# A change to a kernel

A Trainium2 kernel in raw Bass. Each change is traced through the code before it is run; then its result is given, and at the end why.

## The inputs

From the reference program:

~~~python
kernel_name = 'mk_vit_tower_d2_tok_img1024_r4_b76f5e'
~~~

The reference program's inputs, by name, type and shape:

~~~text
x: float32 [64, 3, 96, 96]
L0_tok_W_lin: float32 [256, 768]
L0_tok_b_lin: float32 [256]
L0_tok_class_token: float32 [1, 1, 256]
L0_tok_position_embeddings: float32 [1, 37, 256]
L0_attn_W_up: float32 [256, 256]
L0_attn_b_up: float32 [256]
L0_attn_conv_w: float32 [128, 3]
L0_attn_conv_b: float32 [128]
L0_attn_W_delta: float32 [128, 128]
L0_attn_b_delta: float32 [128]
L0_attn_W_B: float32 [128, 64]
L0_attn_b_B: float32 [64]
L0_attn_W_C: float32 [128, 64]
L0_attn_b_C: float32 [64]
L0_attn_A_log: float32 [128, 64]
L0_attn_D_skip: float32 [128]
L0_attn_W_down: float32 [128, 256]
L0_attn_b_down: float32 [256]
L0_ffn_gate_weight: float32 [8, 256]
L0_ffn_gate_bias: float32 [8]
L0_ffn_up_weights: float32 [8, 128, 256]
L0_ffn_down_weights: float32 [8, 256, 128]
L0_ffn_shared_up_weight: float32 [512, 256]
L0_ffn_shared_down_weight: float32 [256, 512]
L1_attn_W_dq: float32 [256, 64]
L1_attn_W_uq: float32 [64, 256]
L1_attn_W_dkv: float32 [256, 64]
L1_attn_W_uk: float32 [64, 256]
L1_attn_W_uv: float32 [64, 256]
L1_attn_W_o: float32 [256, 256]
L1_ffn_Wr: float32 [256, 8]
L1_ffn_br: float32 [8]
L1_ffn_W1: float32 [8, 256, 512]
L1_ffn_b1: float32 [8, 512]
L1_ffn_W2: float32 [8, 512, 256]
L1_ffn_b2: float32 [8, 256]
~~~

## The kernel

This version passes the check below. Parts that the changes do not touch are left out, as marked.

~~~python
from contextlib import ExitStack
import concourse.bass as bass
from concourse import mybir
P = 128
NI, L = 64, 37
NP = L - 1
T = NI * L
IC = 8
CH = IC * L
NCH = NI // IC
D, HALVES = 256, 2
FK = 6
N = 64
NQ = 4
QI = NI // NQ
QT = QI * L
PAIRS = NI // 2
# ... lines 18 to 20 left out
BLK = 4
NBLK = (L - 1) // BLK
SLOTS = 2 * BLK
# ... lines 24 to 26 left out
THALF = (L + 1) // 2
# ... lines 28 to 36 left out
HEADS, DK = 16, 16
# ... lines 38 to 43 left out
ST = T // P + E8
assert ST % 4 == 2 and ST * P >= (T + E8 * (P - 1)) // P * P
ROW = 2 * D + 2
NR = 5
NOBODY = 1 << 30
F32, BF16, I32 = mybir.dt.float32, mybir.dt.bfloat16, mybir.dt.int32
# ... lines 50 to 52 left out
ds = bass.ds
# ... lines 54 to 58 left out
         ("before", P), ("not_first", E8 * TT), ("tile_ends", TT), ("one8", E8), ("slot_tile", ST),
# ... lines 60 to 75 left out
def bc(ap, axis, n):
    ap = ap.unsqueeze(axis)
    shape = list(ap.shape)
    shape[axis] = n
    return ap.broadcast_to(shape)
def build(nc, small, dense, patches, w_lin, a_rows, up0, dn0, w1, w2, b1, b2, gates_dram, slots,
          rows_dram, delta_dram, h_dram, gate_dram, out):
    with ExitStack() as ctx:
        def sb(name, shape, dt=F32):
            return ctx.enter_context(nc.sbuf_tensor(name, shape, dt))
        def sem(name):
            return ctx.enter_context(nc.semaphore(name))
        RING = SLOTS * STEP
        REST = 16608
        mem = sb("mem", [P, RING + REST])
        AREA = 30720
        def at(off, words, dt=F32):
            v = mem[:, off:off + words]
            return v if dt == F32 else v.bitcast(dt)
        def home(off, words, dt=F32):
            assert off + words <= REST
# ... lines 97 to 103 stand in the diff
        gbc = gflat.rearrange("p (a e t) -> p a e t", a=2, e=E8)
        sq = home(14336, 2 * HALVES * CH).rearrange("p (j k t) -> p j k t", j=2, k=HALVES)
        rstd = home(15520, 2 * CH).rearrange("p (j t) -> p j t", j=2)
        wd = at(29952, NDENSE)
# ... lines 108 to 121 left out
        def carve(words, dt=F32):
            v = area[:, a_off[0]:a_off[0] + words]
# ... lines 124 to 149 stand in the diff
        delta_in = [home(4096 + n * 1024, 1024, BF16).rearrange("p (g t) -> p g t", g=P // 8) for n in range(2)]
        dx_in = [home(6144 + n * 1280, 1024, BF16).rearrange("p (m x n) -> p m x n", m=GROUPS, x=4)
# ... lines 152 to 162 stand in the diff
        sright1 = at(18752, T)
        a_off[0] = 0
        up0s = carve(2 * 1536).rearrange("p (k n) -> p k n", k=2)
        dn0s = carve(12 * D).rearrange("p (j n) -> p j n", j=12)
# ... lines 167 to 212 left out
        ps = ctx.enter_context(nc.psum_tensor("ps", [P, 8, 512], F32))
        def S(name):
            o, w = AT[name]
            return sm[:, o:o + w]
        def W(name):
            o, w = WAT[name]
            return wd[:, o:o + w]
# ... lines 220 to 233 left out
        LN = {n: sem(f"ln_{n}") for n in ("mean", "centered", "squared", "var", "logvar", "rstd", "normed")}
        LN_FROM = {"scan": 0, "moe0": NCH, "attn": 2 * NCH, "moe1": 3 * NCH}
        up_ps, up_left, up_right = sem("up_ps"), sem("up_left"), sem("up_right")
# ... lines 237 to 243 stand in the diff
        h_out, gate_out, kept_back = sem("h_out"), sem("gate_out"), sem("kept_back")
# ... lines 245 to 265 left out
        empty_set, empty_out, bias_in = sem("empty_set"), sem("empty_out"), sem("bias_in")
# ... lines 267 to 334 left out
        def act_rstd(act, s, c, j, bank):
            act.wait_ge(LN["var"], LN_FROM[s] + c + 1)
            act.wait_ge(LN["normed"], LN_FROM[s] + c + 1)
            nc.scalar.activation(rstd[:, j, :], ps[:, bank, 0:CH], ACT.Ln,
                                 bias=S("eps")).then_inc(LN["logvar"], 1)
            act.wait_ge(LN["logvar"], LN_FROM[s] + c + 3)
            nc.scalar.activation(rstd[:, j, :], rstd[:, j, :], ACT.Exp,
                                 scale=-0.5).then_inc(LN["rstd"], 1)
# ... lines 343 to 348 left out
        def dve_scale(dve, s, c, j):
            dve.wait_ge(LN["rstd"], LN_FROM[s] + c + 1)
            dve.wait_ge(LN["centered"], LN_FROM[s] + c + 3)
            nc.vector.tensor_tensor(xn[:, :, ds(c * CH, CH)], xn[:, :, ds(c * CH, CH)],
                                    bc(rstd[:, j, :], 1, HALVES),
                                    ALU.mult).then_inc(LN["normed"], 1)
        def staged(eng, step, lag):
            first = lag + lag % 2
            for k in range(first):
                step(k, k % 2, lambda d: k >= d)
            with eng.Fori(first // 2, NCH // 2) as i:
                for j in range(2):
# ... lines 361 to 366 stand in the diff
            cols = logit_cols(c)
            n = CH + (TP - T if isinstance(c, int) and c == NCH - 1 else 0)
            pe.wait_ge(LN["normed"], LN_FROM[ln] + c + 3)
# ... lines 370 to 448 left out
            def step(c, cj, on):
                if not on(0):
                    return
                n = pieces(c, nt)
                for j in range(n + 2):
                    if on(1) and j == 5:
                        norm_mean(c - 1)
                    if on(1) and j == 8:
                        pe_var(pe, ln, c - 1, 1 - cj, 0)
                    if j < n:
                        g, b = piece(c, j, nt)
                        pe.wait_ge(s["relu"], g + 1)
                        pe_up(up_w, j * P, ds(c * CH, CH), 5 + b).then_inc(s["up"], 1)
                    if j == 0:
                        pe.wait_ge(s["h"], c + 1)
                    if j >= 2:
                        g, b = piece(c, j - 2, nt)
                        pe.wait_ge(s["hid"], g + 4)
                        for m in range(HALVES):
                            mm = nc.tensor.matmul(ps[:, 1 + 2 * cj + m, 0:CH],
                                                  dn_w[:, j - 2, m * P:(m + 1) * P], hid2[:, b, :],
                                                  start=(j == 2 and n == nt), stop=(j == n + 1),
                                                  skip_group_check=True)
                mm.then_inc(s["down"], 1)
# ... lines 473 to 479 left out
            def step(c, cj, on):
                if not on(0):
                    return
                n = pieces(c, nt)
                for j in range(n):
                    g, b = piece(c, j, nt)
                    act.wait_ge(s["up"], g + 1)
                    act.wait_ge(s["hid"], g + 1)
                    nc.scalar.activation(hid[:, b, :], ps[:, 5 + b, 0:CH],
                                         ACT.Relu).then_inc(s["relu"], 1)
                    if on(1) and j == 6:
                        act_square(act, ln, c - 1, 1 - cj)
                if on(1):
                    act_rstd(act, ln, c - 1, 1 - cj, 0)
# ... lines 494 to 497 left out
            def step(c, cj, on):
                if not on(0):
                    dve_center(dve, ln, c - 1, 0)
                    dve_scale(dve, ln, c - 1, 1 - cj)
                    return
                gates_in = s["gates_in0" if cj == 0 else "gates_in1"]
                start = isinstance(c, int) and c == 0
                if start:
                    dve.wait_ge(s["gates_first"], 16)
                else:
                    dve.wait_ge(gates_in, (c - cj) * 8 + 16)
                for j in range(pieces(c, nt)):
                    if start and j == EF:
                        dve.wait_ge(gates_in, 16)
                    g, b = piece(c, j, nt)
                    dve.wait_ge(s["relu"], g + 4)
                    a = hid[:, b, :]
                    if j < E8:
                        nc.vector.tensor_tensor(hid3[:, b, :], a, gbc[:, cj, j, :],
                                                ALU.mult).then_inc(s["gate1"], 1)
                        dve.wait_ge(s["gate1"], c * E8 + j + 1)
                        factor = hid3[:, b, :]
                    else:
                        factor = a
                    nc.vector.tensor_tensor(hid2[:, b, :], a, factor, ALU.mult).then_inc(s["hid"], 1)
                    if on(1) and j == 5:
                        dve_center(dve, ln, c - 1, 0)
                if on(1):
                    dve_scale(dve, ln, c - 1, 1 - cj)
                dve.wait_ge(s["down"], c + 1)
                cs = ds(c * CH, CH)
                nc.vector.tensor_tensor(hF[:, :, cs], hF[:, :, cs], ps[:, 1 + 2 * cj:3 + 2 * cj, 0:CH],
                                        ALU.add).then_inc(s["h"], 1)
# ... lines 531 to 557 left out
        def paired(buf, c0, n):
            i, q = c0 // PAIRS, c0 % PAIRS
            return buf.rearrange("p (q i l) -> p i q l", i=2, l=L)[:, i, q:q + n, :]
        def images(buf, c0, n):
            return buf.rearrange("p (i l) -> p i l", l=L)[:, c0:c0 + n, :]
# ... lines 563 to 581 left out
        def ring_bank(at_):
# ... lines 583 to 588 stand in the diff
        def _(sp):
            for h in range(2):
                ks = slice(h * FK // 2, (h + 1) * FK // 2)
                sp.dma_start(wl[:, ks, :], w_lin[:, ks, :]).then_inc(lin_in[h], 16)
                sp.dma_start(xin[:, 0, ks, :], patches[0, :, ks, :]).then_inc(
# ... lines 594 to 602 left out
            sp.dma_start(a_abs, a_rows).then_inc(a_in, 16)
# ... lines 604 to 611 stand in the diff
            sp.dma_start(gate_dram[:, 0, :], sright).then_inc(gate_out, 16)
            sp.wait_ge(x_ready, NCH)
            sp.dma_start(gate_dram[:, 1, :], xs).then_inc(gate_out, 16)
            def store_rows(which, r, parts, piece_of):
                _, _, t0, t1 = RANGES[r]
# ... lines 617 to 624 left out
            def store_dx(r):
                store_rows(0, r, dx_part, lambda rows, k0, k1: rows[:, 0:k1 - k0, :])
            def store_delta(r):
                l0, l1, _, _ = RANGES[r]
                for i in range(2):
                    for k0, k1 in TOP_TERMS:
                        sp.dma_start(delta_dram[:, k0:k1, i, l0 * PAIRS:l1 * PAIRS],
                                     delta_part[:, 0:k1 - k0, i, l0:l1, :].rearrange("p k l q -> p k (l q)")
                                     ).then_inc(delta_out, 16)
# ... lines 634 to 640 left out
            def load_inject(t):
# ... lines 642 to 647 left out
                for x in range(8):
# ... lines 649 to 673 stand in the diff
                load_inject(t)
# ... lines 675 to 688 left out
            sp.wait_ge(read_ps, 2 * L)
# ... lines 690 to 699 stand in the diff
            sp.dma_start(b1r, b1.partition_broadcast(P)).then_inc(bias_in, 16)
# ... lines 701 to 713 left out
            for u in range(-2, 0):
                load_rows(ST // 4, u)
        @block.gpsimd
# ... lines 717 to 724 stand in the diff
            nc.gpsimd.tensor_copy(a_part[0], a_abs).then_inc(a_step, 1)
            pool.wait_ge(a_step, 1)
            nc.gpsimd.tensor_tensor(a_abs, a_abs, a_part[0], ALU.subtract).then_inc(a_step, 1)
            pool.wait_ge(a_step, 2)
            nc.gpsimd.tensor_copy(a_part[1], a_abs).then_inc(a_step, 1)
            pool.wait_ge(a_step, 3)
            nc.gpsimd.tensor_tensor(a_abs, a_abs, a_part[1], ALU.subtract).then_inc(a_step, 1)
# ... lines 732 to 742 left out
            for e in range(4):
                for i in range(2):
                    nc.gpsimd.tensor_scalar(a_stat[:, :, e, i * N:(i + 1) * N],
                                            a_term.rearrange("p (g n) -> p g n", g=P // 8),
                                            S("own_row")[:, 2 * e + i:2 * e + i + 1], None,
                                            ALU.mult).then_inc(a_ready, 1)
            pool.wait_ge(up_ps, NCH)
# ... lines 750 to 770 stand in the diff
                    pool.wait_ge(read_ps, 2 * (t - SLOTS + 1))
                for i in range(2):
                    for r in range(2):
                        w0 = (y_block(t)[1] * 2 + r) * 8
                        nc.gpsimd.tensor_scalar(
                            c_win4[:, t % SLOTS * 2 + r, :, w0:w0 + 8].rearrange(
                                "p j (x i) -> p j x i", i=2)[:, :, :, i],
                            c_all[:, r * 16:r * 16 + 16, t].rearrange("p (j x) -> p j x", j=4),
                            S("c_half")[:, i:i + 1], None, ALU.mult).then_inc(window, 1)
# ... lines 780 to 785 stand in the diff
                for cj in range(2):
                    c = i * 2 + cj
                    pool.wait_ge(k_copied, c + 1)
                    for p in range(4):
                        pool.wait_ge(scores_ps, c * 4 + p + 1)
                        for a in range(2):
                            for im in range(2):
                                t0 = (2 * p + im) * L
# ... lines 794 to 817 left out
        def _(pe):
            ln = "scan"
            def pe_embed(k, j, on):
                def products(m, start=False):
                    for f in range(FK):
# ... lines 823 to 828 left out
                        mm = nc.tensor.matmul(ps[:, 2 * j + m, 0:IC * NP],
                                              wl[:, f, m * P:(m + 1) * P], xin[:, j, f, :],
                                              start=(f == 0), stop=(f == FK - 1))
                    return mm
                if on(0):
# ... lines 834 to 840 stand in the diff
                    pe.wait_ge(consts_set, 2)
# ... lines 842 to 850 stand in the diff
                    pe.wait_ge(LN["normed"], LN_FROM[ln] + c + 3)
                    pe.wait_ge(up_right, c + 1)
                    for m in range(2):
                        for f in range(HALVES):
                            mm = nc.tensor.matmul(ps[:, 6 + m, 0:CH], w_up[:, f, m * P:(m + 1) * P],
                                                  xn[:, f, ds(c * CH, CH)],
# ... lines 857 to 875 stand in the diff
            pe.wait_ge(up_right, NCH + 1)
            for t in range(2 * THALF):
                th, half = t // 2, t % 2
                mm = nc.tensor.matmul(ps[64 * half:64 * half + 64, 4 + th // 8, th % 8 * N:th % 8 * N + N],
# ... lines 880 to 888 stand in the diff
                                      dx3[:, :, min(t, L - 1)], ident, start=True, stop=True)
# ... lines 890 to 916 left out
            def read_state(t, r):
                yb, tp = y_block(t)
# ... lines 919 to 931 left out
            def turn_y(yb):
                at_ = RING_AT["y", yb]
                pe.wait_ge(y_evicted, yb + 1)
                pe.wait_ge(taken, at_ - DECAY_BANKS + 1)
                for x in range(4):
                    mm = nc.tensor.matmul(ps[:, ring_bank(at_), 0:P], y_rows[yb % 2][:, x * P:(x + 1) * P],
                                          S("turn")[:, x * P:(x + 1) * P], start=(x == 0), stop=(x == 3))
                mm.then_inc(made, 1)
            pe.wait_ge(a_ready, 8)
# ... lines 941 to 947 stand in the diff
                                              delta_in[0][64 * r:64 * r + 64, g, :], start=True, stop=True)
# ... lines 949 to 956 stand in the diff
                        inject(t, m)
# ... lines 958 to 1149 left out
            nc.tensor.matmul(ps[:, 1, 0:TT * E8], S("before"), onehot, start=True, stop=True)
# ... lines 1151 to 1212 left out
        def _(act):
# ... lines 1214 to 1216 left out
            act.sem_inc(LN["logvar"], 2)
# ... lines 1218 to 1221 left out
            def act_embed(k, j, on):
                if on(1):
                    act_square(act, ln, k - 1, 1 - j)
                if on(2):
                    c = k - 2
                    act.wait_ge(up_ps, c + 1)
                    nc.scalar.activation(leftp[:, ds(c * IC, IC), 2:L + 2],
                                         ps[:, 6, 0:CH].rearrange("p (i l) -> p i l", i=IC),
# ... lines 1230 to 1290 stand in the diff
                nc.scalar.activation(decay_slots[b % 2][:, :, 4 * k:4 * k + 4],
                                     ps[:, ring_bank(at_), :].rearrange("p (e t) -> p t e", e=4),
                                     ACT.Exp).then_inc(taken, 1)
            def evict_rows(yb):
                act.wait_ge(read_ps, 4 * yb + 2)
                if yb >= 2:
                    act.wait_ge(made, RING_AT["y", yb - 2] + 1)
                nc.scalar.activation(y_rows[yb % 2], ps[:, Y_BANK, :], ACT.Copy).then_inc(y_evicted, 1)
# ... lines 1299 to 1304 stand in the diff
                                     ACT.Copy).then_inc(taken, 1)
            def copy_grown(t, m):
                for half in range(2):
                    act.wait_ge(grown, 4 * t + m - 1 + half + 1)
                    quad = 2 * m + half
# ... lines 1310 to 1318 stand in the diff
                for m in range(GROUPS):
# ... lines 1320 to 1325 left out
                    for b, k in quads_made(t, m) if t < L else []:
                        if k == 0:
                            act.wait_ge(read_ps, 2 * (BLK * (b - 1) + 1))
                            act.wait_ge(multed, 2 * (BLK * (b - 1) + 1))
                            act.wait_ge(seeded, 4 * (BLK * (b - 1) + 1))
# ... lines 1331 to 1336 stand in the diff
            def act_down(k, j, on):
# ... lines 1338 to 1358 left out
            def act_queries(c, cj):
                act.wait_ge(q_ps, c + 1)
                nc.scalar.activation(qT[cj], ps[:, 6:8, 0:CH], ACT.Copy,
                                     scale=DK ** -0.5).then_inc(q_copied, 1)
# ... lines 1363 to 1451 left out
        def _(dve):
# ... lines 1453 to 1459 left out
            for m in range(HALVES):
# ... lines 1461 to 1463 left out
                nc.vector.tensor_tensor(posb[:, m, 0:1], pos[:, 0:1], S("cls")[:, m:m + 1],
                                        ALU.add).then_inc(pos_ready, 1)
# ... lines 1466 to 1469 left out
            dve.sem_inc(embedded, 4)
            ln = "scan"
            dve.sem_inc(LN["centered"], 2)
# ... lines 1473 to 1478 stand in the diff
                    dve.wait_ge(embedded_ps, k + 1)
                    for m in range(HALVES):
# ... lines 1481 to 1488 stand in the diff
                    dve.wait_ge(up_left, c + 1)
                    nc.vector.tensor_scalar(cv[:, images, :], leftp[:, images, 0:L], w[:, 0:1],
                                            S("conv_b"), ALU.mult, ALU.add).then_inc(conv_step, 1)
                    for s_ in (1, 2):
                        dve.wait_ge(conv_step, c * 3 + s_)
# ... lines 1494 to 1544 stand in the diff
                if m == 0 and (t - 1) % BLK == 0:
# ... lines 1546 to 1549 left out
                nc.vector.tensor_tensor(now[:, gs], now[:, gs], before[:, gs], ALU.mult).then_inc(multed, 1)
# ... lines 1551 to 1573 left out
            for c in range(NCH):
                cs = slice(c * CH, (c + 1) * CH)
# ... lines 1576 to 1583 left out
            def dve_down(k, j, on):
                if on(0):
                    cs = ds(k * CH, CH)
# ... lines 1587 to 1805 left out
    jj, half, r, own_x, i = np.unravel_index(row, (4, 2, 2, 4, 2))
# ... lines 1807 to 1863 left out
    slots = nc.dram_tensor("slots", (ST * P, ROW), F32, kind="Internal").ap()
# ... lines 1865 to 1870 left out
    got = run_bass_kernel_spmd(nc, [arrays], core_ids=[0]).results[0]["out_h"]
    return got.reshape(NI, L, D)
~~~

## The check

Each version is built for the chip and then run in the instruction-level simulator with its race detector on. The run must end, and the outputs must be finite and agree with the reference within bounds. A version can fail by a data race, a semaphore race, a deadlock, NaN or inf, wrong values, a read of memory that it has not written, or a refusal by the build. The simulator fills memory that was never written with NaN and refuses most reads of bytes that still belong to an earlier tile. The race detector takes semaphore waits and drains, with what follows from them, as order. Queue order serves between TensorE's matmuls and transposes, except in the row-tile case below; on another engine it does not order a compute instruction's write after an earlier compute instruction's read, whatever the distance. It also counts as data races, when nothing orders them, two engines on one PSUM bank and 32-partition quadrant, reads included; two matmuls from different row tiles of one tiling mode into one bank and quadrant; and two Pool instructions in which different Q7 cores both read or both write the same 16 partitions, the cores being counted from each operand's start partition. A wait on an engine's compute instruction covers its earlier compute instructions. Most reads of SBUF or PSUM bytes last written under another tensor's name are refused, padding included.

## Change 1, to the kernel above

~~~diff
--- before.py
+++ after.py
@@ -97,7 +97,7 @@
             return at(RING + off, words, dt)
         hT = home(0, HALVES * T).rearrange("p (a i l) -> p a i l", a=HALVES, i=NI)
         hF = hT.rearrange("p a i l -> p a (i l)")
-        hT0 = at(16704, HALVES * T).rearrange("p (a i l) -> p a i l", a=HALVES, i=NI)
+        hT0 = at(16416, HALVES * T).rearrange("p (a i l) -> p a i l", a=HALVES, i=NI)
         hF0 = hT0.rearrange("p a i l -> p a (i l)")
         xn = home(4736, HALVES * TP).rearrange("p (a t) -> p a t", a=HALVES)
         gflat = home(9600, 2 * E8 * CH)
@@ -124,26 +124,28 @@
             a_off[0] += words
             assert a_off[0] <= AREA, a_off[0]
             return v if dt == F32 else v.bitcast(dt)
-        xin = at(21440, 2 * FK * IC * NP).rearrange("p (j k n) -> p j k n", j=2, k=FK)
-        wl = at(24896, FK * D).rearrange("p (k d) -> p k d", k=FK)
-        empty = at(27552, ROW)
+        xin = at(24704, 2 * FK * IC * NP).rearrange("p (j k n) -> p j k n", j=2, k=FK)
+        wl = at(28160, FK * D).rearrange("p (k d) -> p k d", k=FK)
+        empty = at(29504, ROW)
         leftp = at(0, NI * (L + 2)).rearrange("p (i l) -> p i l", i=NI)
         cv = at(2496, T).rearrange("p (i l) -> p i l", i=NI)
         cvF = cv.rearrange("p i l -> p (i l)")
         sright = at(4864, T)
         xs = at(7232, T)
-        dz = at(9600, T)
-        dx = dz
+        dx = at(9600, T)
         delta = at(11968, T)
-        a_abs = at(9600, P // 8 * N)
-        a_part = [at(10624 + k * P // 16 * N, P // 16 * N, BF16) for k in range(3)]
-        a_term = at(12160, P // 16 * N, BF16)
-        b_rest = at(0, THALF * P).rearrange("p (t n) -> p t n", t=THALF)
-        dx_rest = at(2432, THALF * P).rearrange("p (t n) -> p t n", t=THALF)
-        delta_rest = at(14336, T).rearrange("p (i l q) -> p i l q", i=2, l=L)
-        dx_part = at(16704, 3 * THALF * P // 2, BF16).rearrange("p (k t n) -> p k t n", k=3, t=THALF)
-        b_part = at(20352, 3 * THALF * P // 2, BF16).rearrange("p (k t n) -> p k t n", k=3, t=THALF)
-        delta_part = at(24000, 3 * T // 2, BF16).rearrange("p (k i l q) -> p k i l q", k=3, i=2, l=L)
+        a_abs = home(11168, P // 8 * N)
+        a_part = [home(12192 + k * P // 16 * N, P // 16 * N, BF16) for k in range(3)]
+        a_term = home(13728, P // 16 * N, BF16)
+        sig = at(14336, 4 * CH).rearrange("p (w j t) -> p w j t", w=2, j=2)
+        z_now = at(15520, 2 * CH).rearrange("p (j t) -> p j t", j=2)
+        cut_now = at(16112, CH).rearrange("p (l q) -> p l q", l=L)
+        dx_rest = [home(15584 + n * 512, 512).rearrange("p (t n) -> p t n", t=4) for n in range(2)]
+        dx_part = at(16416, 3 * THALF * P // 2, BF16).rearrange("p (k t n) -> p k t n", k=3, t=THALF)
+        b_part = at(24704, 3 * THALF * P // 2, BF16).rearrange("p (k t n) -> p k t n", k=3, t=THALF)
+        b_rest = [at(0, 4 * P).rearrange("p (t n) -> p t n", t=4),
+                  home(11168, (THALF - 4) * P).rearrange("p (t n) -> p t n", t=THALF - 4)]
+        delta_part = at(21152, 3 * T // 2, BF16).rearrange("p (k i l q) -> p k i l q", k=3, i=2, l=L)
         slot = [at(n * STEP, STEP) for n in range(SLOTS)]
         decay_slots = [at(n * BLK * STEP, BLK * STEP).rearrange("p (t d) -> p t d", d=P) for n in range(2)]
         a_stat = home(0, 4096, BF16).rearrange("p (g e n) -> p g e n", g=P // 8, e=4)
@@ -152,11 +154,11 @@
                  for n in range(INJ)]
         b_in = [home(6144 + n * 1280 + 1024, 256, BF16).rearrange("p (m n) -> p m n", m=GROUPS)
                 for n in range(INJ)]
-        yF = home(9984, T)
+        yF = home(11168, T)
         y3 = yF.rearrange("p (i l) -> p i l", i=NI)
-        c_win = home(12352, SLOTS * 256)
+        c_win = home(13536, SLOTS * 256)
         c_win4 = c_win.rearrange("p (s j w) -> p s j w", s=2 * SLOTS, j=4)
-        c_all = home(14400, PAIRS * L).rearrange("p (q l) -> p q l", q=PAIRS)
+        c_all = home(9984, PAIRS * L).rearrange("p (q l) -> p q l", q=PAIRS)
         y_rows = [home(15584 + n * 512, 512) for n in range(2)]
         gated = yF
         xs1 = at(16384, T)
@@ -237,7 +239,7 @@
         conv_step, x_ready = sem("conv_step"), sem("x_ready")
         zc_ps, z_copied, c_copied = sem("zc_ps"), sem("z_copied"), sem("c_copied")
         soft_step, delta_ready, dx_ready = sem("soft_step"), sem("delta_ready"), sem("dx_ready")
-        right_ready, soft_abs = sem("right_ready"), sem("soft_abs")
+        right_ready, soft_abs, sig_step = sem("right_ready"), sem("soft_abs"), sem("sig_step")
         a_in, a_exp, a_step, a_ready = sem("a_in"), sem("a_exp"), sem("a_step"), sem("a_ready")
         b_ps, b_biased, b_split = sem("b_ps"), sem("b_biased"), sem("b_split")
         dx_ps, piece_copied, piece_cut = sem("dx_ps"), sem("piece_copied"), sem("piece_cut")
@@ -361,6 +363,10 @@
                     step(i * 2 + j, j, lambda d: True)
             for k in range(NCH, NCH + lag):
                 step(k, k % 2, lambda d: k - d < NCH)
+        LAG = 7
+        def chunks_in_step(step):
+            for k in range(NCH + LAG):
+                step(k, k % 2, lambda d: 0 <= k - d < NCH)
         def logit_cols(c):
             return ds(c * CH, CH + (TP - T if isinstance(c, int) and c == NCH - 1 else 0))
         def pe_logits(pe, s, ln, c, bank, w):
@@ -583,6 +589,9 @@
             return at_ % DECAY_BANKS
         def block_taken(b):
             return RING_AT[b, QUADS - 1] + 1
+        CUTS, DX_CUTS = 2 * NCH, 10
+        def pair_rows(c):
+            return c * IC // PAIRS, slice(c * IC % PAIRS, c * IC % PAIRS + IC)
         RANGES = ((0, 9, 0, 4), (9, L, 4, THALF))
         DX_BANKS = (0, 1, 2, 3, 7)
         @block.sync
@@ -604,8 +613,6 @@
             with sp.Fori(1, NCH // 2) as i:
                 for j in range(2):
                     load_patches(i * 2 + j, j)
-            sp.wait_ge(empty_set, 2)
-            sp.dma_start(slots.rearrange("(t p) w -> p t w", p=P), bc(empty, 1, ST)).then_inc(empty_out, 16)
             sp.wait_ge(embedded, 4 + 2 * NCH)
             sp.dma_start(h_dram, hF0).then_inc(h_out, 16)
             sp.wait_ge(right_ready, NCH)
@@ -649,25 +656,24 @@
                     rows = slice(16 * x, 16 * x + 16)
                     sp.dma_start(dx_in[n][rows, :, x % 4, :], dx_rows[rows]).then_inc(inject_in[n], 16)
                 sp.dma_start(b_in[n], b_rows).then_inc(inject_in[n], 16)
+            sp.wait_ge(piece_cut, CUTS)
+            store_delta(0)
             sp.wait_ge(b_split, 4)
             store_b(0)
-            sp.wait_ge(piece_cut, 3)
-            store_delta(0)
             sp.wait_ge(zeros_set, 4)
             sp.wait_ge(delta_out, 16 * 6)
             load_delta(0)
-            sp.wait_ge(piece_cut, 8)
+            sp.wait_ge(piece_cut, CUTS + 2)
             store_dx(0)
             load_delta(1)
             sp.wait_ge(factors_out, 16 * 12)
             for t in range(INJ):
                 load_inject(t)
-            sp.wait_ge(piece_cut, 6)
             store_delta(1)
+            sp.wait_ge(piece_cut, CUTS + DX_CUTS)
+            store_dx(1)
             sp.wait_ge(b_split, 8)
             store_b(1)
-            sp.wait_ge(piece_cut, 16)
-            store_dx(1)
             for t in range(INJ, L):
                 if t == 8:
                     sp.wait_ge(factors_out, 16 * 24)
@@ -690,10 +696,11 @@
             sp.wait_ge(added, 2 * L)
             sp.dma_start(up0s, up0).then_inc(ffn0_in, 16)
             sp.dma_start(dn0s, dn0).then_inc(ffn0_in, 16)
-            sp.wait_ge(empty_out, 16)
             sp.wait_ge(scan_h, NCH + 2)
             sp.dma_start(w1s, w1).then_inc(ffn1_in, 16)
             sp.dma_start(w2s, w2).then_inc(ffn1_in, 16)
+            sp.wait_ge(empty_set, 2)
+            sp.dma_start(slots.rearrange("(t p) w -> p t w", p=P), bc(empty, 1, ST)).then_inc(empty_out, 16)
             sp_gates(sp, MOE["moe0"])
             sp.wait_ge(attn_h, NCH)
             sp.wait_ge(MOE["moe1"]["logits_turned"], 1)
@@ -717,8 +724,6 @@
         def _(pool):
             nc.gpsimd.memset(ones[:], 1.0 / D).then_inc(consts_set, 1)
             nc.gpsimd.memset(leftp, 0.0).then_inc(consts_set, 1)
-            nc.gpsimd.memset(empty[:, 0:ROW - 1], 0.0).then_inc(empty_set, 1)
-            nc.gpsimd.memset(empty[:, ROW - 1:ROW].bitcast(I32), NOBODY).then_inc(empty_set, 1)
             nc.gpsimd.iota(token[:], pattern=[[P, TT]], base=0, channel_multiplier=1).then_inc(token_set, 1)
             pool.wait_ge(small_in, 16)
             pool.wait_ge(a_exp, 1)
@@ -750,21 +755,24 @@
             for n in range(INJ):
                 nc.gpsimd.memset(dx_in[n], 0.0).then_inc(zeros_set, 1)
             pool.wait_ge(LN["normed"], LN_FROM["scan"] + NCH + 2)
+            pool.wait_ge(a_ready, 8)
             nc.gpsimd.memset(c_win, 0.0).then_inc(zeros_set, 1)
             pool.wait_ge(h_out, 16)
             for r, (_, _, t0, t1) in enumerate(RANGES):
                 ts = slice(t0, t1)
-                pool.wait_ge(b_biased, 2 if r == 0 else 6)
-                nc.gpsimd.tensor_copy(b_part[:, 0, ts, :], b_rest[:, ts, :]).then_inc(b_split, 1)
+                rest = b_rest[r]
+                pool.wait_ge(b_biased, 2 if r == 0 else 8)
+                if r == 1:
+                    pool.wait_ge(piece_cut, CUTS + DX_CUTS)
+                nc.gpsimd.tensor_copy(b_part[:, 0, ts, :], rest).then_inc(b_split, 1)
                 pool.wait_ge(b_split, 4 * r + 1)
-                nc.gpsimd.tensor_tensor(b_rest[:, ts, :], b_rest[:, ts, :], b_part[:, 0, ts, :],
+                nc.gpsimd.tensor_tensor(rest, rest, b_part[:, 0, ts, :], ALU.subtract).then_inc(b_split, 1)
+                pool.wait_ge(b_split, 4 * r + 2)
+                nc.gpsimd.tensor_copy(b_part[:, 1, ts, :], rest).then_inc(b_split, 1)
+                pool.wait_ge(b_split, 4 * r + 3)
+                nc.gpsimd.tensor_tensor(b_part[:, 2, ts, :], rest, b_part[:, 1, ts, :],
                                         ALU.subtract).then_inc(b_split, 1)
-                pool.wait_ge(b_split, 4 * r + 2)
-                nc.gpsimd.tensor_copy(b_part[:, 1, ts, :], b_rest[:, ts, :]).then_inc(b_split, 1)
-                pool.wait_ge(b_split, 4 * r + 3)
-                nc.gpsimd.tensor_tensor(b_part[:, 2, ts, :], b_rest[:, ts, :], b_part[:, 1, ts, :],
-                                        ALU.subtract).then_inc(b_split, 1)
-            pool.wait_ge(c_copied, NCH + 2)
+            pool.wait_ge(c_copied, NCH)
             pool.wait_ge(zeros_set, 4)
             for t in range(L):
                 if t >= SLOTS:
@@ -780,6 +788,8 @@
             pool.wait_ge(injected, 2 * L)
             pool.wait_ge(grown, 4 * L)
             nc.gpsimd.memset(xn[:, :, T:TP], 0.0).then_inc(zeros_set, 1)
+            nc.gpsimd.memset(empty[:, 0:ROW - 1], 0.0).then_inc(empty_set, 1)
+            nc.gpsimd.memset(empty[:, ROW - 1:ROW].bitcast(I32), NOBODY).then_inc(empty_set, 1)
             mask = S("head_of_row")
             pool.wait_ge(MOE["moe0"]["h"], NCH + 2)
             with pool.Fori(0, NCH // 2) as i:
@@ -834,7 +844,7 @@
                     start = isinstance(k, int) and k == 0
                     if not start:
                         pe.wait_ge(patches_in[j], (k - j) * 8 + 16)
-                    if not isinstance(k, int):
+                    if k >= 2:
                         pe.wait_ge(embedded, k * 2 + 2)
                     products(0, start)
                 if isinstance(k, int) and k == 1:
@@ -842,9 +852,25 @@
                     pe.wait_ge(pos_ready, 6)
                 if on(1):
                     pe.wait_ge(embedded, k * 2 + 4)
+                    if on(5):
+                        pe.wait_ge(z_copied, k - 4)
                     pe_mean(pe, ln, k - 1, 4)
                 if on(0):
                     products(1).then_inc(embedded_ps, 1)
+                if on(4):
+                    c = k - 4
+                    i = pair_rows(c)[0]
+                    pe.wait_ge(x_ready, c + 1)
+                    pe.wait_ge(LN["logvar"], LN_FROM[ln] + min(k - 2, NCH - 1) + 3)
+                    if c >= 1:
+                        pe.wait_ge(c_copied, c)
+                    nc.tensor.matmul(ps[64 * i:64 * i + 64, 5, 0:CH], w_c, paired(xs, c * IC, IC),
+                                     start=True, stop=True)
+                    pe.wait_ge(LN["centered"], LN_FROM[ln] + min(k - 1, NCH - 1) + 3)
+                    if c >= 1:
+                        pe.wait_ge(z_copied, c)
+                    nc.tensor.matmul(ps[:, 4, 0:CH], W("w_delta"), paired(xs, c * IC, IC),
+                                     start=True, stop=True).then_inc(zc_ps, 1)
                 if on(2):
                     c = k - 2
                     pe.wait_ge(dense_in, 16)
@@ -857,19 +883,14 @@
                                                   start=(f == 0), stop=(f == 1))
                     mm.then_inc(up_ps, 1)
                 if on(1):
+                    if on(4):
+                        pe.wait_ge(c_copied, k - 3)
                     pe_var(pe, ln, k - 1, 1 - j, 5)
-            staged(pe, pe_embed, 2)
+            w_b, w_c = W("w_bc")[:, 0:N], W("w_bc")[:, N:2 * N]
+            chunks_in_step(pe_embed)
             pe.wait_ge(embedded, 4 + 2 * NCH)
-            w_b, w_c = W("w_bc")[:, 0:N], W("w_bc")[:, N:2 * N]
-            for c in range(NCH):
-                i = c * 2 // NCH
-                pe.wait_ge(x_ready, c + 1)
-                pe.wait_ge(z_copied, c + 1)
-                nc.tensor.matmul(ps[:, c % 2, 0:CH], W("w_delta"), paired(xs, c * IC, IC),
-                                 start=True, stop=True)
-                pe.wait_ge(c_copied, c + 1)
-                nc.tensor.matmul(ps[64 * i:64 * i + 64, 2 + c % 2, 0:CH], w_c, paired(xs, c * IC, IC),
-                                 start=True, stop=True).then_inc(zc_ps, 1)
+            pe.wait_ge(c_copied, NCH)
+            pe.wait_ge(z_copied, NCH)
             xs3 = xs.rearrange("p (i l) -> p i l", i=NI)
             dx3 = dx.rearrange("p (i l) -> p i l", i=NI)
             pe.wait_ge(LN["normed"], LN_FROM["scan"] + NCH + 2)
@@ -880,9 +901,7 @@
                                       xs3[:, :, min(t, L - 1)], w_b, start=True, stop=True)
                 if t % 16 == 15 or t == L:
                     mm.then_inc(b_ps, 1)
-            pe.wait_ge(dx_ready, NQ)
-            pe.wait_ge(z_copied, NCH + 2)
-            pe.wait_ge(c_copied, NCH + 2)
+            pe.wait_ge(dx_ready, NCH)
             for t in range(2 * THALF):
                 th, half = t // 2, t % 2
                 mm = nc.tensor.matmul(ps[64 * half:64 * half + 64, DX_BANKS[th // 4], th % 4 * P:th % 4 * P + P],
@@ -941,7 +960,7 @@
             pe.wait_ge(delta_loaded[0], 16)
             for k in range(QUADS):
                 if k < DECAY_BANKS:
-                    pe.wait_ge(piece_cut, 6 + 2 * k + 1)
+                    pe.wait_ge(piece_cut, CUTS + 2 * k + 1)
                     g, r = k // 2, k % 2
                     for e in range(4):
                         mm = nc.tensor.matmul(ps[:, k, e * BT:(e + 1) * BT], a_stat[64 * r:64 * r + 64, g, e, :],
@@ -949,8 +968,8 @@
                     mm.then_inc(made, 1)
                 else:
                     make_quad(0, k)
-            pe.wait_ge(piece_cut, 15)
-            pe.wait_ge(b_biased, 6)
+            pe.wait_ge(piece_cut, CUTS + DX_CUTS - 1)
+            pe.wait_ge(b_biased, 8)
             for t in range(L + 1):
                 for m in range(GROUPS):
                     if t < L and m % 2 == 0:
@@ -1230,61 +1249,66 @@
                                          ACT.Identity, bias=S("b_up")[:, 0:1]).then_inc(up_left, 1)
                     nc.scalar.activation(sright[:, ds(c * CH, CH)], ps[:, 7, 0:CH], ACT.Identity,
                                          bias=S("b_up")[:, 1:2]).then_inc(up_right, 1)
+                if on(5):
+                    c = k - 5
+                    cs = ds(c * CH, CH)
+                    act.wait_ge(soft_abs, c + 1)
+                    nc.scalar.activation(delta[:, cs], delta[:, cs], ACT.Exp).then_inc(soft_step, 1)
+                    act.wait_ge(soft_step, 2 * c + 1)
+                    nc.scalar.activation(delta[:, cs], delta[:, cs], ACT.Ln, bias=1.0).then_inc(soft_step, 1)
+                if on(7):
+                    c = k - 7
+                    i, qs = pair_rows(c)
+                    act.wait_ge(piece_cut, 2 * c + 1)
+                    nc.scalar.activation(delta_part[:, 1, i, :, qs], cut_now, ACT.Copy).then_inc(piece_copied, 1)
+                if on(6):
+                    c = k - 6
+                    i, qs = pair_rows(c)
+                    act.wait_ge(delta_ready, c + 1)
+                    nc.scalar.activation(delta_part[:, 0, i, :, qs],
+                                         delta[:, c * CH:(c + 1) * CH].rearrange("p (q l) -> p l q", q=IC),
+                                         ACT.Copy).then_inc(piece_copied, 1)
+                if on(4):
+                    c = k - 4
+                    i, qs = pair_rows(c)
+                    half = slice(64 * i, 64 * i + 64)
+                    act.wait_ge(zc_ps, c + 1)
+                    nc.scalar.activation(c_all[half, qs, :], ps[half, 5, 0:CH].rearrange("p (q l) -> p q l", q=IC),
+                                         ACT.Identity, bias=S("b_cc")[half]).then_inc(c_copied, 1)
+                    if c >= 2:
+                        act.wait_ge(delta_ready, c - 1)
+                    nc.scalar.activation(z_now[:, c % 2, :], ps[:, 4, 0:CH], ACT.Identity,
+                                         bias=S("b_delta")).then_inc(z_copied, 1)
                 if on(1):
                     act_rstd(act, ln, k - 1, 1 - j, 5)
-            staged(act, act_embed, 2)
-            nc.scalar.preload_act_table(ACT.Silu)
-            def act_silu(k, j, on):
-                if on(0):
-                    act.wait_ge(conv_step, k * 3 + 3)
-                    nc.scalar.activation(paired(xs, k * IC, IC), images(cvF, k * IC, IC),
-                                         ACT.Silu).then_inc(x_ready, 1)
-                if on(1):
-                    c = k - 1
-                    act.wait_ge(zc_ps, c + 1)
-                    nc.scalar.activation(dz[:, ds(c * CH, CH)], ps[:, 1 - j, 0:CH], ACT.Identity,
-                                         bias=S("b_delta")).then_inc(z_copied, 1)
-                    half = slice(64 * (c * 2 // NCH), 64 * (c * 2 // NCH) + 64)
-                    pairs_of = slice(c * IC % PAIRS, c * IC % PAIRS + IC)
-                    nc.scalar.activation(c_all[half, pairs_of, :],
-                                         ps[half, 3 - j, 0:CH].rearrange("p (q l) -> p q l", q=IC),
-                                         ACT.Identity, bias=S("b_cc")[half]).then_inc(c_copied, 1)
-                if on(0):
-                    nc.scalar.activation(sright[:, ds(k * CH, CH)], sright[:, ds(k * CH, CH)],
-                                         ACT.Silu).then_inc(right_ready, 1)
-            act.wait_ge(up_right, NCH + 1)
-            act.sem_inc(z_copied, 2)
-            act.sem_inc(c_copied, 2)
-            act.wait_ge(LN["normed"], LN_FROM["scan"] + NCH + 2)
-            act.wait_ge(a_ready, 8)
-            for k in range(NCH + 1):
-                act_silu(k, k % 2, lambda d: 0 <= k - d < NCH)
-            nc.scalar.preload_act_table_set("natural_log_exp_and_others")
-            act.wait_ge(z_copied, NCH + 2)
-            for q in range(NQ):
-                qs = slice(q * QT, (q + 1) * QT)
-                act.wait_ge(soft_abs, q + 1)
-                nc.scalar.activation(delta[:, qs], delta[:, qs], ACT.Exp).then_inc(soft_step, 1)
-                act.wait_ge(soft_step, 2 * q + 1)
-                nc.scalar.activation(delta[:, qs], delta[:, qs], ACT.Ln, bias=1.0).then_inc(soft_step, 1)
-            delta4 = delta.rearrange("p (i q l) -> p i l q", i=2, q=PAIRS)
-            act.wait_ge(delta_ready, NQ)
+                if on(3):
+                    c = k - 3
+                    cs = slice(c * CH, (c + 1) * CH)
+                    act.wait_ge(conv_step, c * 3 + 3)
+                    act.wait_ge(up_right, c + 2)
+                    if c >= 2:
+                        act.wait_ge(x_ready, c - 1)
+                        act.wait_ge(right_ready, c - 1)
+                    for w_, arg in enumerate((cvF[:, cs], sright[:, cs])):
+                        nc.scalar.activation(sig[:, w_, c % 2, :], arg, ACT.Exp, scale=-1.0).then_inc(sig_step, 1)
+                    for w_ in range(2):
+                        act.wait_ge(sig_step, 6 * c + 1 + w_)
+                        nc.scalar.activation(sig[:, w_, c % 2, :], sig[:, w_, c % 2, :], ACT.Ln,
+                                             bias=1.0).then_inc(sig_step, 1)
+                    for w_ in range(2):
+                        act.wait_ge(sig_step, 6 * c + 3 + w_)
+                        nc.scalar.activation(sig[:, w_, c % 2, :], sig[:, w_, c % 2, :], ACT.Exp,
+                                             scale=-1.0).then_inc(sig_step, 1)
+            chunks_in_step(act_embed)
             act.wait_ge(h_out, 16)
-            for r, (l0, l1, _, _) in enumerate(RANGES):
-                for i in range(2):
-                    nc.scalar.activation(delta_part[:, 0, i, l0:l1, :], delta4[:, i, l0:l1, :],
-                                         ACT.Copy).then_inc(piece_copied, 1)
-                act.wait_ge(piece_cut, 3 * r + 2)
-                nc.scalar.activation(delta_part[:, 1, :, l0:l1, :], delta_rest[:, :, l0:l1, :],
-                                     ACT.Copy).then_inc(piece_copied, 1)
             for k in range(5):
                 ts = slice(4 * k, min(4 * k + 4, THALF))
                 n = (ts.stop - ts.start) * P
                 act.wait_ge(dx_ps, k + 1)
                 nc.scalar.activation(dx_part[:, 0, ts, :].rearrange("p t n -> p (t n)"), ps[:, DX_BANKS[k], 0:n],
                                      ACT.Copy).then_inc(piece_copied, 1)
-                act.wait_ge(piece_cut, 6 + 2 * k + 1)
-                nc.scalar.activation(dx_part[:, 1, ts, :], dx_rest[:, ts, :], ACT.Copy).then_inc(piece_copied, 1)
+                act.wait_ge(piece_cut, CUTS + 2 * k + 1)
+                nc.scalar.activation(dx_part[:, 1, ts, :], dx_rest[k % 2][:, 0:ts.stop - ts.start, :], ACT.Copy).then_inc(piece_copied, 1)
             def exp_quad(b, k):
                 at_ = RING_AT[b, k]
                 act.wait_ge(made, at_ + 1)
@@ -1299,6 +1323,8 @@
             def copy_y(yb):
                 at_ = RING_AT["y", yb]
                 act.wait_ge(made, at_ + 1)
+                if yb == 0:
+                    act.wait_ge(b_split, 8)
                 got = ps[:, ring_bank(at_), 0:P].rearrange("p (i l) -> p i l", i=NI)
                 n = 1 if yb == 0 else 2
                 nc.scalar.activation(y3[:, :, max(2 * yb - 1, 0):2 * yb + 1], got[:, :, 2 - n:2],
@@ -1310,9 +1336,9 @@
                     nc.scalar.activation(slot[slot_of(t)][:, quad * 512:(quad + 1) * 512], ps[:, GROW_BANK + half, :],
                                          ACT.Copy).then_inc(copied, 1)
             act.wait_ge(gate_out, 32)
-            act.wait_ge(dx_ready, NQ)
-            act.wait_ge(piece_cut, 16)
-            act.wait_ge(b_split, 8)
+            act.wait_ge(dx_ready, NCH)
+            act.wait_ge(piece_cut, CUTS + DX_CUTS)
+            act.wait_ge(b_split, 4)
             for k in range(QUADS):
                 exp_quad(0, k)
             for t in range(L + 1):
@@ -1331,6 +1357,7 @@
                             if b == 1:
                                 act.wait_ge(delta_out, 16 * 12)
                                 act.wait_ge(factors_out, 16 * 24)
+                                act.wait_ge(b_split, 8)
                         exp_quad(b, k)
             copy_y(NYB - 1)
             ln = "moe0"
@@ -1473,6 +1500,14 @@
             dve.sem_inc(LN["normed"], 2)
             w = S("conv_w")
             def dve_embed(k, j, on):
+                if on(4):
+                    c = k - 4
+                    dve.wait_ge(sig_step, 6 * c + 6)
+                    nc.vector.tensor_tensor(paired(xs, c * IC, IC), cv[:, c * IC:(c + 1) * IC, :],
+                                            sig[:, 0, c % 2, :].rearrange("p (i l) -> p i l", i=IC),
+                                            ALU.mult).then_inc(x_ready, 1)
+                    nc.vector.tensor_tensor(sright[:, c * CH:(c + 1) * CH], sright[:, c * CH:(c + 1) * CH],
+                                            sig[:, 1, c % 2, :], ALU.mult).then_inc(right_ready, 1)
                 if on(1):
                     dve_center(dve, ln, k - 1, 4)
                 if on(0):
@@ -1481,8 +1516,19 @@
                         nc.vector.tensor_tensor(hT0[:, m, ds(k * IC, IC), 1:L],
                                                 ps[:, 2 * j + m, 0:IC * NP].rearrange("p (i l) -> p i l", i=IC),
                                                 bc(posb[:, m, 1:L], 1, IC), ALU.add).then_inc(embedded, 1)
+                if on(5):
+                    c = k - 5
+                    cs = slice(c * CH, (c + 1) * CH)
+                    dve.wait_ge(soft_step, 2 * c + 2)
+                    nc.vector.scalar_tensor_tensor(out=delta[:, cs], in0=z_now[:, c % 2, :], scalar=0.0,
+                                                   in1=delta[:, cs], op0=ALU.max,
+                                                   op1=ALU.add).then_inc(delta_ready, 1)
                 if on(1):
                     dve_scale(dve, ln, k - 1, 1 - j)
+                if on(5):
+                    dve.wait_ge(delta_ready, c + 1)
+                    nc.vector.tensor_tensor(paired(dx, c * IC, IC), delta[:, cs].rearrange("p (q l) -> p q l", q=IC),
+                                            paired(xs, c * IC, IC), ALU.mult).then_inc(dx_ready, 1)
                 if on(2):
                     c = k - 2
                     images = ds(c * IC, IC)
@@ -1494,51 +1540,50 @@
                         nc.vector.scalar_tensor_tensor(out=cv[:, images, :], in0=leftp[:, images, s_:L + s_],
                                                        scalar=w[:, s_:s_ + 1], in1=cv[:, images, :],
                                                        op0=ALU.mult, op1=ALU.add).then_inc(conv_step, 1)
-            staged(dve, dve_embed, 2)
-            for q in range(NQ):
-                qs = slice(q * QT, (q + 1) * QT)
-                dve.wait_ge(z_copied, (q + 1) * NCH // NQ + 2)
-                nc.vector.scalar_tensor_tensor(out=delta[:, qs], in0=dz[:, qs], scalar=-1.0,
-                                               in1=dz[:, qs], op0=ALU.mult,
-                                               op1=ALU.min).then_inc(soft_abs, 1)
+                if on(7):
+                    c = k - 7
+                    i, qs = pair_rows(c)
+                    dve.wait_ge(piece_copied, 2 * c + 2)
+                    nc.vector.tensor_tensor(delta_part[:, 2, i, :, qs], cut_now, delta_part[:, 1, i, :, qs],
+                                            ALU.subtract).then_inc(piece_cut, 1)
+                if on(6):
+                    c = k - 6
+                    i, qs = pair_rows(c)
+                    dve.wait_ge(piece_copied, 2 * c + 1)
+                    if c >= 1:
+                        dve.wait_ge(piece_cut, 2 * c)
+                    nc.vector.tensor_tensor(cut_now, delta[:, c * CH:(c + 1) * CH].rearrange("p (q l) -> p l q", q=IC),
+                                            delta_part[:, 0, i, :, qs], ALU.subtract).then_inc(piece_cut, 1)
+                if on(4):
+                    c = k - 4
+                    cs = slice(c * CH, (c + 1) * CH)
+                    dve.wait_ge(z_copied, c + 1)
+                    nc.vector.scalar_tensor_tensor(out=delta[:, cs], in0=z_now[:, c % 2, :], scalar=-1.0,
+                                                   in1=z_now[:, c % 2, :], op0=ALU.mult,
+                                                   op1=ALU.min).then_inc(soft_abs, 1)
+            chunks_in_step(dve_embed)
             dve.wait_ge(x_ready, NCH)
-            for k in range(3):
-                n = min(8, THALF - 8 * k)
+            dve.wait_ge(a_ready, 8)
+            for k, t0, t1 in ((0, 0, 4), (0, 4, 8), (1, 8, 16), (2, 16, THALF)):
+                n = t1 - t0
                 dve.wait_ge(b_ps, k + 1)
+                rest = b_rest[0] if t0 == 0 else b_rest[1][:, t0 - 4:t1 - 4, :]
                 for i in range(2):
-                    got = ps[:, 4 + k, 0:n * N].rearrange("p (t n) -> p t n", t=n)
-                    rest = b_rest[:, 8 * k:8 * k + n, i * N:(i + 1) * N]
-                    nc.vector.scalar_tensor_tensor(out=rest, in0=got, scalar=S("own_half")[:, i:i + 1],
+                    got = ps[:, 4 + k, (t0 - 8 * k) * N:(t1 - 8 * k) * N].rearrange("p (t n) -> p t n", t=n)
+                    nc.vector.scalar_tensor_tensor(out=rest[:, :, i * N:(i + 1) * N], in0=got,
+                                                   scalar=S("own_half")[:, i:i + 1],
                                                    in1=bc(S("b_b")[:, i * N:(i + 1) * N], 1, n),
                                                    op0=ALU.mult, op1=ALU.add).then_inc(b_biased, 1)
-            for q in range(NQ):
-                qs = slice(q * QT, (q + 1) * QT)
-                dve.wait_ge(soft_step, 2 * q + 2)
-                nc.vector.scalar_tensor_tensor(out=delta[:, qs], in0=dz[:, qs], scalar=0.0,
-                                               in1=delta[:, qs], op0=ALU.max,
-                                               op1=ALU.add).then_inc(delta_ready, 1)
-            dve.wait_ge(delta_ready, NQ)
-            for q in range(NQ):
-                nc.vector.tensor_tensor(paired(dx, q * QI, QI), images(delta, q * QI, QI), paired(xs, q * QI, QI),
-                                        ALU.mult).then_inc(dx_ready, 1)
-            delta4 = delta.rearrange("p (i q l) -> p i l q", i=2, q=PAIRS)
-            for r, (l0, l1, _, _) in enumerate(RANGES):
-                for i in range(2):
-                    dve.wait_ge(piece_copied, 3 * r + i + 1)
-                    nc.vector.tensor_tensor(delta_rest[:, i, l0:l1, :], delta4[:, i, l0:l1, :],
-                                            delta_part[:, 0, i, l0:l1, :], ALU.subtract).then_inc(piece_cut, 1)
-                dve.wait_ge(piece_copied, 3 * r + 3)
-                nc.vector.tensor_tensor(delta_part[:, 2, :, l0:l1, :], delta_rest[:, :, l0:l1, :],
-                                        delta_part[:, 1, :, l0:l1, :], ALU.subtract).then_inc(piece_cut, 1)
             for k in range(5):
                 ts = slice(4 * k, min(4 * k + 4, THALF))
                 n = ts.stop - ts.start
-                dve.wait_ge(piece_copied, 6 + 2 * k + 1)
-                nc.vector.tensor_tensor(dx_rest[:, ts, :],
+                rest = dx_rest[k % 2][:, 0:n, :]
+                dve.wait_ge(piece_copied, CUTS + 2 * k + 1)
+                nc.vector.tensor_tensor(rest,
                                         ps[:, DX_BANKS[k], 0:n * P].rearrange("p (t n) -> p t n", t=n),
                                         dx_part[:, 0, ts, :], ALU.subtract).then_inc(piece_cut, 1)
-                dve.wait_ge(piece_copied, 6 + 2 * k + 2)
-                nc.vector.tensor_tensor(dx_part[:, 2, ts, :], dx_rest[:, ts, :], dx_part[:, 1, ts, :],
+                dve.wait_ge(piece_copied, CUTS + 2 * k + 2)
+                nc.vector.tensor_tensor(dx_part[:, 2, ts, :], rest, dx_part[:, 1, ts, :],
                                         ALU.subtract).then_inc(piece_cut, 1)
             GW = GP * P
             def decay_state(t, m):
~~~

### Trace

1. The hunks in order.
   - `hT0`, `xin`, `wl`, `empty` and the whole scan staging area are re-addressed. `dz` goes. `sig`, `z_now`, `cut_now` and two `dx_rest` and `b_rest` buffers arrive. `yF`, `c_win` and `c_all` move.
   - `sig_step`, `chunks_in_step` (LAG 7), `CUTS`, `DX_CUTS` and `pair_rows` are added.
   - SP: the fill of `slots` moves late, the `empty_out` wait goes, and the stores are reordered.
   - Pool: the `empty` memsets move after the scan; `b_split`, `a_ready` and `c_copied` waits change.
   - PE: the z and c matmuls enter the embed steps in banks 4 and 5.
   - ACT and DVE: silu becomes Exp/Ln/Exp, and softplus, dx and the delta split run per chunk.

2. Sizes. `decay_slots` views BLK*STEP words with 128-word rows, and `exp_quad` fills 128 of them, so STEP = 4096 and RING = 32768; `home` lies above the ring. Does the new map overlap?
   - Ring: leftp 0-2496, cv -4864, sright -7232, xs -9600, dx -11968, delta -14336, sig -15520, z_now -16112, cut_now -16408.
   - Then hT0 16416-21152, delta_part -24704, xin -28160, wl -29696, wd from 29952.
   - No two that are live in the embed phase meet. `dx_part` (16416-20064) lies on hT0; `b_part` (24704-28352) lies on xin and wl.

3. Home offsets: xn 4736-9600, c_all 9984-11168, a_abs 11168-12192, a_part -13728, a_term -14240, sq 14336-15520, rstd -16112. Later come b_rest[1] 11168-13088, yF -13536, c_win -15584, dx_rest 15584-16608 = REST. Mem does not grow.

4. Overlays.
   - b_rest[1] over a_abs: DVE has `dve.wait_ge(a_ready, 8)`, and Pool's earlier reads are covered.
   - c_win over a_term, sq and rstd: Pool waits normed NCH+2 and a_ready 8.
   - yF over b_rest[1]: `copy_y` with yb 0 waits b_split 8.
   - dx_rest over rstd: DVE waits piece_copied, behind dx_ps, which PE issues after the normed wait.
   - dx_part over hT0: ACT waits h_out 16 and dx_ps.
   - b_rest[0] over leftp: x_ready NCH follows sig, which follows the last conv.

5. PSUM bank 4, step k. `pe_mean` of chunk k-1 waits `z_copied >= k-4`, so z of chunk k-5 has been read. For k=5 that is 1, chunk 0. Then z of chunk k-4 waits centered min(k-1,7)+3; centered starts at 2, so k=4 waits 6, the count after chunk 3. At k=11 it waits 10, the final value. No engine still reads bank 4.

6. Bank 5. c waits logvar min(k-2,7)+3: k=4 gives 5, chunk 2's Ln, the last var written in step 3. It also waits c_copied of the chunk before. `pe_var` then waits c_copied k-3, chunk k-4's copy. The two-quadrant output of c and the full var never coincide with a reader. zc_ps rides on the later matmul and covers the c matmul.

7. Can the new order deadlock? Middle step k=7:
   - DVE first needs sig_step 24 (chunk 3), made by ACT at the end of step 6. x_ready becomes 4.
   - PE mean(6) needs z_copied 3 (ACT step 6). Center(6), products and embed(7) follow.
   - PE c(3) needs x_ready 4; z(3) needs centered of chunk 6. Then up(5) needs normed of chunk 5, from step 6.
   - ACT: square(6), up eviction(5), softplus(2) on soft_abs 3 from DVE step 6, part 1 of chunk 0 on piece_cut 1 from step 6, part 0 of chunk 1 on delta_ready 2 from step 6, then c and z copies of chunk 3.
   - PE var(6) needs that c copy. ACT rstd(6) follows, then DVE scale(6).
   - ACT sig(4) needs conv_step 15, from DVE step 6, and up_right 6 from chunk 4.
   Every edge points to an earlier step or an earlier place in this one. The cycle suspected between c_copied and rstd does not exist, because ACT copies before `act_rstd`.

8. Split counters. ACT per step puts part 1 of k-7 before part 0 of k-6: step 6 gives 1, step 7 gives 2 and 3, step 14 gives 16. So part 0 of c is 2c+1 and part 1 is 2c+2. DVE runs cut 2 before cut 1 likewise. All waits agree; the last is 16 = CUTS. The dx counts run from 17 to 26, and SP's CUTS+2 and CUTS+10 match.

9. Buffer reuse on DVE and ACT, which queue order does not cover.
   - cut_now: cut 1 waits piece_cut 2c, after cut 2 of the chunk before, which itself waited for ACT's read.
   - dx_rest[0] at k=2: DVE waits piece_copied CUTS+5. ACT issued that after waiting piece_cut CUTS+3, which is later than DVE's cut 2 of k=0 (CUTS+2). The earlier DVE read is covered.
   - sig slot c%2: ACT waits x_ready and right_ready c-1. z_now: ACT waits delta_ready c-1.
   - dx reads xs and delta: the delta_ready c+1 wait covers the DVE write of xs.

10. Values. exp(-ln(1+exp(-x))) is the sigmoid, so x times it is silu; softplus keeps max(z,0)+ln(1+exp(-|z|)). delta is in natural image order, chunk c giving i = c//4 and q from c%4*8, as the old `delta4` had. `b_biased` reaches 8 in four passes of two, and slices 0-4, 4-8, 8-16, 16-19 read banks 4, 4, 5, 6 in agreement with th//8. The Trainium skill's ScalarE page lists a natural_log_exp set holding Exp and Ln, so the removed preloads affect time, not results.

11. After the embed. ACT's block-0 decays overwrite 0-16384: it waits gate_out 32, dx_ready 8, piece_cut 26, b_split 4, and dx_ps already covers PE's dx reads. Block 1 adds delta_out, factors_out and b_split 8. SP issues store_b(1) ahead of `load_inject(t)` for t >= INJ, and Pool's r=1 waits only piece_cut 26, so no cycle arises. PE reuses dx banks 0-2 after CUTS+2k+1 and banks 3 and 7 after CUTS+9.

12. `empty` at 29504-30018 is now written after grown 4L and read by the late DMA. Of the printed buffers it meets only dead wl, wd and ring slot 7, last used around t=32, four steps before the end; PE's counters past that step precede the memset. SP's fill precedes `sp_gates`, and Pool memsets before waiting on moe0, so there is no deadlock. Whether a carved weight buffer reaches 29504, and who waits empty_out before `slots` is scattered, lies in left-out lines.

13. No printed line yields a fault. The riskiest access is bank 5 shared by var and c, closed by `pe.wait_ge(c_copied, k - 3)` and the logvar wait. The residual risk is the late `empty` fill, as a data race. The forecast is a pass.

Verdict before the run: it passes the check (chance of passing: 73 in 100).

### Result

The version passed the check.

## Why change 1 passed

A near version failed with a data race:

~~~text
RaceCondition: Single-core race (core 0)
WRITE(mem) without proper synchronization with prior op READ(mem) which is Pool instruction #13, but this WRITE is only synchronized with Pool instructions through #6.
Prior Instruction I-694 :  PL TensorCopy wait:S[a_step]>=4 out=[dt.bfloat16@mem_set+91968:[[98752, 128], [1, 1024]]] in=[dt.float32@mem_set+43936:[[49376, 128], [1, 1024]]]  update:S[a_step]++1
[cut]
~~~

From that version to this one:

~~~diff
--- before.py
+++ after.py
@@ -1564,4 +1564,5 @@
             chunks_in_step(dve_embed)
             dve.wait_ge(x_ready, NCH)
+            dve.wait_ge(a_ready, 8)
             for k, t0, t1 in ((0, 0, 4), (0, 4, 8), (1, 8, 16), (2, 16, THALF)):
                 n = t1 - t0
~~~

The easiest place to break was the new home of `b_rest[1]`. It starts at `home(11168, ...)`, the first word of `a_abs`. It takes (19 − 4) × 128 = 1920 words, so it ends at 13088 and covers all 1024 words of `a_abs`, `a_part[0]` and part of `a_part[1]`. Pool reads and writes those while splitting `a_rows`.

The two printed DVE waits beside it, `x_ready` and `b_ps`, count DVE and PE work, and by the message nothing before this write reaches the end of Pool's split. `dve.wait_ge(a_ready, 8)` does. The eight `a_ready` increments sit on the last Pool products of that block, and by the check's rule a wait on an engine's compute instruction covers its earlier compute instructions.

The near version differs only in lacking that wait. Its message names the Pool `TensorCopy` reading fp32 at 43936 = 32768 + 11168, which is `a_abs`, and writing bf16 at 91968 / 2 = 45984 = 32768 + 13216, which is `a_part[2]`. The racing write reached Pool only "through #6", while the read is #13. The message as cut does not name the writer; likely it is the first DVE write of `b_rest[1]`, in the (4, 8) pass. The rule is the check's, confirmed by the message.

On a chip. No chip run of this version is shown, and a pass in the simulator leaves that open.

The trace in hindsight. The forecast was right, and step 4 decided it: it found `b_rest[1]` over `a_abs` and quoted `dve.wait_ge(a_ready, 8)`, the very line the near version lacks.

Step 11 is false in one place: "Pool's r=1 waits only piece_cut 26". That pass also executes `pool.wait_ge(b_biased, 2 if r == 0 else 8)`, so it waits `b_biased` 8 too. No cycle follows.

Step 1 overstates two hunks. The diff leaves `leftp`, `cv`, `sright`, `xs` and `delta` where they were, so not the whole staging area is re-addressed. Pool's `b_split` waits keep their values; it is its `b_biased` wait that changes, and a `piece_cut` wait is added.

Step 12 rested on a guess about slot 7's last use, and on left-out lines for the carved buffers and any `empty_out` wait. The pass settles its data-race doubt about the late `empty` fill, in the simulator only.

To carry over. When a staging buffer moves onto memory that another engine used as scratch, find the wait or drain that, with what follows from it, orders the new writer after that engine's last scratch access. Here only DVE's `a_ready` wait supplied it for `b_rest[1]`.
